# A change to a kernel

A Trainium2 kernel in Tile for eight cores. Each change is traced through the code before it is run; then its result is given, and at the end why.

## The inputs

From the reference program:

~~~python
kernel_name = 'mk_seq_preln_d1_jaxref_r4_45ac32'
~~~

The reference program's inputs, by name, type and shape, before any split over the cores:

~~~text
L0_attn_x: bfloat16 [2, 2048, 256]
L0_attn_W_B: bfloat16 [16, 256]
L0_attn_W_C: bfloat16 [16, 256]
L0_attn_W_dt1: bfloat16 [64, 256]
L0_attn_W_dt2: bfloat16 [256, 64]
L0_attn_b_dt2: bfloat16 [256]
L0_attn_log_A: bfloat16 [256, 16]
L0_attn_D_skip: bfloat16 [256]
L0_ffn_Wr: bfloat16 [256, 8]
L0_ffn_br: bfloat16 [8]
L0_ffn_W1: bfloat16 [8, 256, 1024]
L0_ffn_b1: bfloat16 [8, 1024]
L0_ffn_W2: bfloat16 [8, 1024, 256]
L0_ffn_b2: bfloat16 [8, 256]
~~~

## The kernel

This version passes the check below. Lines that stand in the diff are not repeated here, as marked.

~~~python
from contextlib import ExitStack
import concourse.bass as bass
import concourse.tile as tile
from concourse import mybir
A = mybir.ActivationFunctionType
OP = mybir.AluOpType
AX = mybir.AxisListType
F32 = mybir.dt.float32
F16 = mybir.dt.float16
BF = mybir.dt.bfloat16
PSUM = bass.MemoryType.PSUM
GROUP = [list(range(8))]
A2A = "R P S F -> S P R F"
T, D, N, R, E, H = 2048, 256, 16, 64, 8, 1024
NB = 4
TB = T // NB
KB = TB // 128
CAP = 128
QUARTER = ("core_b", "hbm")
def input_shard_spec():
    return {
        "L0_attn_x": ("core_a", None, None),
        "L0_attn_W_dt2": (QUARTER, None),
        "L0_attn_b_dt2": (QUARTER,),
        "L0_attn_log_A": (QUARTER, None),
        "L0_attn_D_skip": (QUARTER,),
    }
def bc(ap, axis, n):
    v = ap.unsqueeze(axis)
    return v.broadcast_to([n if i == axis else d for i, d in enumerate(v.shape)])
def kernel(tc, ins, outs):
    nc = tc.nc
    out = outs[0]
    x = ins["L0_attn_x"]
    V, S, G, PE = nc.vector, nc.scalar, nc.gpsimd, nc.tensor
    with (
        tc.tile_pool(name="const", bufs=1) as cp,
        tc.tile_pool(name="wts", bufs=1) as wp,
        tc.tile_pool(name="keep", bufs=1) as kp,
    ):
        xt = [kp.tile([128, KB, D], BF, name=f"xt{j}") for j in range(NB)]
        xo = [kp.tile([128, KB, 64], BF, name=f"xo{j}") for j in range(NB)]
        wst = cp.tile([96, D], BF, name="wst")
        wd2 = cp.tile([64, R], BF, name="wd2")
        la = cp.tile([128, N], BF, name="la")
        lat = cp.tile([8, 128], BF, name="lat")
        wd2T = cp.tile([65, 128], BF, name="wd2T")
        dsk = cp.tile([64, 1], BF, name="dsk")
        logA = ins["L0_attn_log_A"]
        S.preload_act_table_set("natural_log_exp_and_others")
        xsrc = x[0, :, :].rearrange("(j k p) d -> j p k d", j=NB, p=128)
        nc.sync.dma_start(out=xt[0][:, 0:2], in_=xsrc[0][:, 0:2])
        nc.sync.dma_start(out=xt[0][:, 2:4], in_=xsrc[0][:, 2:4])
        nc.scalar.dma_start(out=wst[0:16, :], in_=ins["L0_attn_W_B"][:, :])
        nc.scalar.dma_start(out=wst[16:32, :], in_=ins["L0_attn_W_C"][:, :])
        nc.scalar.dma_start(out=wst[32:96, :], in_=ins["L0_attn_W_dt1"][:, :])
        nc.scalar.dma_start(out=wd2[:], in_=ins["L0_attn_W_dt2"][:, :])
        nc.scalar.dma_start(out=xt[1][:], in_=xsrc[1])
        pid = nc.sync.partition_id()
        dq = pid % 4
        def load_xo(j):
            src = x[0, j * TB:(j + 1) * TB, bass.ds(dq * 64, 64)].rearrange("(k p) d -> p k d", p=128)
            nc.sync.dma_start(out=xo[j][:], in_=src)
        load_xo(0)
        nc.sync.dma_start(out=wd2T[64:65, 0:64], in_=ins["L0_attn_b_dt2"][None, :])
        nc.sync.dma_start(out=wd2T[64:65, 64:128], in_=ins["L0_attn_b_dt2"][None, :])
        nc.sync.dma_start(out=lat[:], in_=logA[:, :].flatten().rearrange("(i p) -> i p", p=128))
        nc.sync.dma_start(out=dsk[:], in_=ins["L0_attn_D_skip"][:].unsqueeze(1))
        load_xo(1)
        ones = cp.tile([128, 128], F32, name="ones")
        idf = cp.tile([128, 128], F32, name="idf")
        G.memset(ones[:], 1.0)
        G.affine_select(out=idf[:], in_=ones[:], compare_op=OP.is_equal, fill=0.0, base=0,
                        pattern=[[-1, 128]], channel_multiplier=1)
        idb = cp.tile([128, 128], BF, name="idb")
        idh = cp.tile([128, 128], F16, name="idh")
        nidh = cp.tile([128, 128], F16, name="nidh")
        G.dma_start(out=la[0:64, :], in_=logA[:, :])
        G.dma_start(out=la[64:128, :], in_=logA[:, :])
        G.tensor_copy(idb[:], idf[:])
        G.tensor_copy(idh[:], idf[:])
        G.tensor_scalar(nidh[:], idf[:], -1.0, None, OP.mult)
        eps = cp.tile([128, 1], F32, name="eps")
        V.memset(eps[:], 1e-5)
        wbr = cp.tile([128, 2, 128], BF, name="wbr")
        wcr = cp.tile([128, 2, 128], BF, name="wcr")
        wd1T = cp.tile([128, 2, R], BF, name="wd1T")
        selA = cp.tile([128, 64, N], F16, name="selA")
        ysel = cp.tile([128, 8, 128], F16, name="ysel")
        ninv = cp.tile([128, 128], F16, name="ninv")
        d1 = [kp.tile([65, TB], BF, name=f"d1{j}") for j in range(2)]
        for j in range(2):
            V.memset(d1[j][64:65, :], 1.0)
        V.memset(ysel[:], 0.0)
        V.memset(ninv[:], 0.0)
        w_all = [kp.tile([128, 2 + T], F16, name=f"w_all{i}") for i in range(8)]
        for i in range(8):
            G.memset(w_all[i][:, 0:2], 0.0)
        xd = [kp.tile([128, TB], F16, name=f"xd{j}") for j in range(2)]
# ... lines 100 to 116 stand in the diff
        with (
            tc.tile_pool(name="wk", bufs=2) as wk,
            tc.tile_pool(name="hot", bufs=4) as hot,
            tc.tile_pool(name="ptp", bufs=1, space=PSUM) as ptp,
            tc.tile_pool(name="pdw", bufs=2, space=PSUM) as pdw,
# ... lines 122 to 127 stand in the diff
                    PE.transpose(p[:, k, :], wst[:, k * 128:(k + 1) * 128], idb[0:96, 0:96])
                S.copy(wd1T[:], p[:, :, 32:96])
                for k in range(2):
# ... lines 131 to 137 stand in the diff
            nA = cp.tile([128, N], F32, name="nA")
            inv = cp.tile([64, N], F32, name="inv")
            Ap = cp.tile([128, 8], F32, name="Ap")
            d8 = cp.tile([128, 8], F32, name="d8")
            def wprep2():
                S.activation(Aq[:], la[:], A.Exp)
                G.tensor_scalar(nA[:], Aq[:], -1.0, None, OP.mult)
                for h in range(2):
# ... lines 146 to 152 stand in the diff
                V.reciprocal(Ap[:], Ap[:])
                V.tensor_reduce(d8[:], idf[:].rearrange("p (a n) -> p a n", n=N), AX.X, OP.add)
                for i in range(8):
                    G.tensor_scalar(ysel[:, i, 8 * i:8 * i + 8], d8[:], Ap[:, i:i + 1], None, OP.mult)
# ... lines 157 to 163 stand in the diff
            def p0(j, ks):
                B = blk[j]
                if ks[0] == 0:
                    B["st"] = wk.tile([128, KB, 6], F32, name="st")
                    B["mv"] = wk.tile([128, KB, 2], F32, name="mv")
                for k in ks:
                    V.bn_stats(B["st"][:, k], xt[j][:, k])
                for k in ks:
                    V.bn_aggr(B["mv"][:, k], B["st"][:, k])
            def p1(j):
                B = blk[j]
                B["rs"] = rs = wk.tile([128, KB], F32, name="rs")
                B["nm"] = nm = wk.tile([128, KB], F32, name="nm")
                S.activation(rs[:], B["mv"][:, :, 1], A.Ln, bias=eps[:])
                S.activation(rs[:], rs[:], A.Exp, scale=-0.5)
                V.scalar_tensor_tensor(nm[:], B["mv"][:, :, 0], -1.0, rs[:], OP.mult, OP.mult)
            def p2(j):
                B = blk[j]
                B["xn"] = wk.tile([128, KB, D], F16, name="xn")
                B["xon"] = wk.tile([128, KB, 64], F16, name="xon")
                rs, nm = B["rs"], B["nm"]
                for k in range(KB):
                    (V if j < 2 else G).tensor_scalar(B["xon"][:, k], xo[j][:, k], rs[:, k:k + 1], nm[:, k:k + 1],
                                                      OP.mult, OP.add)
                for k in range(KB):
                    if j < 2:
                        V.tensor_scalar(B["xn"][:, k], xt[j][:, k], rs[:, k:k + 1], nm[:, k:k + 1], OP.mult, OP.add)
                    else:
# ... lines 192 to 198 stand in the diff
                S.copy(B["xoT"][:], po[:])
                B["xrep"] = wk.tile([128, 8, TB], F16, name="xrep")
                for i in range(8):
                    nc.sync.dma_start(out=B["xrep"][:, i], in_=bc(B["xoT"][8 * i:8 * i + 8, :], 1, 16))
                pt = ptp.tile([128, 2, TB], F16, name="pt", tag="tp")
                for h in range(2):
                    for k in range(KB):
                        PE.transpose(pt[:, h, k * 128:(k + 1) * 128], B["xn"][:, k, h * 128:(h + 1) * 128], idh[:])
                B["xnT"] = wk.tile([128, 2, TB], F16, name="xnT")
                for h in range(2):
                    (V.tensor_copy if j == 0 and h else S.copy)(B["xnT"][:, h], pt[:, h])
            def loads(j):
                if j + 2 < NB:
# ... lines 212 to 234 stand in the diff
                (V.tensor_copy if j == 0 and name == "Br" else S.copy)(B[name][:], pb[:])
            def p5(j):
                B = blk[j]
                pr = ptp.tile([128, TB], F32, name="pr", tag="tp")
                PE.matmul(pr[:], wd2T[:], B["d1"][:], start=True, stop=True)
                B["xd"] = xd[j % 2]
                ab = wk.tile([128, TB], F32, name="ab")
                S.activation(ab[64:128], pr[64:128], A.Abs)
                S.activation(ab[64:128], ab[64:128], A.Exp, scale=-1.0)
                S.activation(B["xd"][64:128], ab[64:128], A.Ln, bias=1.0)
                S.activation(B["xd"][0:64], pr[0:64], A.Relu)
            def p7(j):
                B = blk[j]
                CB = wk.tile([128, TB], F16, name="CB")
                (V if j == 0 else G).tensor_tensor(CB[:], B["Br"][:], B["Cr"][:], OP.mult)
                B["CB"] = CB
            def p8(j):
                B = blk[j]
                pc = ptp.tile([128, TB], F32, name="pc", tag="tp")
                PE.matmul(pc[:], ninv[:], B["CB"][:], start=True, stop=True)
                B["m"] = wk.tile([64, TB], F16, name="m")
                V.scalar_tensor_tensor(B["m"][:], pc[0:64], dsk[:], B["xoT"][:], OP.add, OP.mult)
            stp = [dict() for _ in range(8 * NB)]
# ... lines 258 to 274 stand in the diff
                j, i = divmod(s, 8)
                g = wk.tile([128, TB], F16, name=f"g{i}")
                stp[s]["g"] = g
                V.tensor_tensor_scan(g[:], stp[s]["pw"][:], stp[s]["a"][:],
                                     0.0 if j == 0 else stp[s - 8]["g"][:, TB - 1:TB], OP.add, OP.mult)
            def st_q(s):
                j, i = divmod(s, 8)
                stp[s]["q"] = hot.tile([128, TB], F16, name="q")
                (G if i in (2, 5) else V).tensor_tensor(stp[s]["q"][:], stp[s]["g"][:], blk[j]["Cr"][:], OP.mult)
            def st_y(s):
                j, i = divmod(s, 8)
                if i == 0:
# ... lines 287 to 293 stand in the diff
            def fin(j):
                B = blk[j]
                snd = wk.tile([64, 8, 64], F16, name="snd")
                S.copy(snd[:].rearrange("p a b -> p (a b)"), B["py"][0:64, :])
                B["snd"] = snd
            def open_a2a(j):
                B = blk[j]
                B["rcv"] = wk.tile([64, 8, 64], F16, name="rcv")
                B["ccx"] = tc.collective(replica_groups=GROUP, shared_outs=[B["rcv"][:]], sems=1)
                B["cc"] = B["ccx"].__enter__()
            def send_a2a(j):
                B = blk[j]
                inc = B["cc"].remote_dma_broadcast_einops(B["rcv"][:], B["snd"][:], remote_sem=B["cc"].sems[0],
                                                          rearrange=A2A)
                B["cc"].wait_inc(B["cc"].sems[0], inc, acquire=[B["rcv"][:]])
# ... lines 309 to 355 stand in the diff
            for j in range(NB):
                o = 8 * j
                if j:
                    n = [o + k for k in (-14, -13, -12, -11, -10, -9, -8, -7, -6, -5, -3, -8)]
                    if j == 1:
                        n = [-1, -1, -1, -1, 0, 1, 2, 2, 3, 4, 5, 2]
                    at(n[0], p0, j, [0, 1])
                    at(n[1], p0, j, [2, 3])
                    at(n[2], p1, j)
                    at(n[3], p2, j)
                    at(n[4], p3, j)
                    at(n[5], p4, j)
                    at(n[6], proj, j, wbr, "Br")
                    at(n[7], p5, j)
                    at(n[8], proj, j, wcr, "Cr")
                    at(n[9], p7, j)
# ... lines 372 to 408 stand in the diff
                for off, f in stages:
                    if max(0, off) <= s + off < NS:
                        f(s + off)
                for f in todo.get(s, []):
                    f()
        with (
# ... lines 415 to 448 stand in the diff
                V.tensor_copy(ohT[0:8], po2[:])
                pcn = pr1.tile([128, E], F32, name="pcn")
                for j in range(NB):
# ... lines 452 to 458 stand in the diff
            y = mk.tile([128, NB, D], F32, name="y")
            def gather(cc, j):
                V.tensor_copy(yb[j][:], y[:, j])
                inc = cc.remote_dma_broadcast_einops(ev[j][:], yb[j][:], remote_sem=cc.sems[j],
                                                     repeat="R p f -> S p R f")
                cc.wait_inc(cc.sems[j], inc, acquire=[ev[j][:]])
                for b in range(2):
# ... lines 466 to 487 stand in the diff
                    drow = mw.tile([128, NB * 128], F16, name="drow")
                    S.copy(drow[:], pdr[:].rearrange("p a b -> p (a b)"))
# ... lines 490 to 503 stand in the diff
                        for hb in range(8):
                            for k in range(2):
                                PE.matmul(ph[:, hb], w1[:, e, k, hb * 128:(hb + 1) * 128], xs[:, k, e * CAP:(e + 1) * CAP],
                                          start=k == 0, stop=False)
                            PE.matmul(ph[:, hb], b1p[:, hb * 128:(hb + 1) * 128], selb[:, e, 0:CAP], start=False, stop=True)
                        hg = mw.tile([128, 8, CAP], BF, name="hg")
                        S.activation(hg[:], ph[:], A.Gelu)
                        pys = pg.tile([128, D], F32, name="pys", bufs=1)
                        for hb in range(8):
                            PE.matmul(pys[:], hg[:, hb], w2[:, e, hb], start=hb == 0, stop=hb == 7)
                        V.tensor_copy(ys[:, e], pys[:])
                    for j in range(NB):
                        pu = pg.tile([128, D], F32, name="pu", bufs=1)
                        for e in range(E):
                            PE.matmul(pu[:], permT[:, e, j * 128:(j + 1) * 128], ys[:, e], start=e == 0,
                                      stop=(rd > 0 and e == E - 1))
                        if rd == 0:
                            PE.matmul(pu[:], ohT[:, j], b2p[:], start=False, stop=True)
                            V.tensor_tensor(y[:, j], pu[:], x1[:, j], OP.add)
                        else:
                            V.tensor_tensor(y[:, j], pu[:], y[:, j], OP.add)
            with tc.collective(replica_groups=GROUP, shared_outs=[e[:] for e in ev], sems=NB) as cc:
                moe_round(0)
                for j in range(NB):
                    gather(cc, j)
~~~

## The check

Each version is built for the chip and then run in the instruction-level simulator with its race detector on. The run must end, and the outputs must be finite and agree with the reference within bounds. A version can fail by a data race, a semaphore race, a deadlock, NaN or inf, wrong values, a read of memory that it has not written, or a refusal by the build. The simulator fills memory that was never written with NaN and refuses most reads of bytes that still belong to an earlier tile. Tile gives a tile its slot at its first write; tiles of one tag take their slots in the order in which the code first writes them, while other ready work may be reordered; a deadlock over slots is found when the kernel is built.

## Change 1, to the kernel above

~~~diff
--- before.py
+++ after.py
@@ -100,17 +100,28 @@
         x1 = kp.tile([128, NB, D], F32, name="x1")
         xn2 = kp.tile([128, NB, D], F16, name="xn2")
         oh = kp.tile([128, NB, E], F16, name="oh")
-        wr = cp.tile([128, 2, E], BF, name="wr")
-        wrf = cp.tile([128, 2, E], F32, name="wrf")
+        mf = kp.tile([128, NB], F32, name="mf")
+        dst = kp.tile([128, NB], F32, name="dst")
+        rank = kp.tile([128, NB], F32, name="rank")
+        dest = kp.tile([128, NB], F32, name="dest")
+        perm = [kp.tile([128, E * CAP], F16, name=f"perm{j}") for j in range(NB)]
+        xs = kp.tile([128, 2, E * CAP], BF, name="xs")
+        wr = cp.tile([64, 4, E], BF, name="wr")
+        nws = cp.tile([128, E], F32, name="nws")
         brb = cp.tile([128, E], BF, name="brb")
         iota8 = cp.tile([128, E], F32, name="iota8")
-        G.iota(iota8[:], pattern=[[1, E]], base=0, channel_multiplier=0, allow_small_or_imprecise_dtypes=True)
+        iotaE = cp.tile([128, E], F16, name="iotaE")
+        iot = cp.tile([128, E * CAP], F16, name="iot")
+        iop = cp.tile([128, E], F32, name="iop")
+        tri = cp.tile([128, 128], F16, name="tri")
+        onh = cp.tile([128, 128], F16, name="onh")
+        onb = cp.tile([64, 128], BF, name="onb")
+        selb = cp.tile([128, E, 128], BF, name="selb")
+        ohT = cp.tile([128, NB, 128], BF, name="ohT")
         w1 = wp.tile([128, E, 2, H], BF, name="w1")
         w2 = wp.tile([128, E, 8, D], BF, name="w2")
         b1p = wp.tile([128, H], BF, name="b1p")
         b2p = wp.tile([128, D], BF, name="b2p")
-        G.memset(b1p[:], 0.0)
-        G.memset(b2p[:], 0.0)
         def load_expert(e):
             nc.sync.dma_start(out=w1[:, e], in_=ins["L0_ffn_W1"][e].rearrange("(k p) h -> p k h", p=128))
             nc.sync.dma_start(out=w2[:, e], in_=ins["L0_ffn_W2"][e].rearrange("(k p) d -> p k d", p=128))
@@ -122,6 +133,31 @@
             ExitStack() as sched,
         ):
             sched.enter_context(tc.manual_schedule())
+            def warm(n):
+                pwm = ptp.tile([128, 512], F32, name="pwm", tag="py")
+                for _ in range(n):
+                    PE.matmul(pwm[:], ysel[:, 0], ysel[:, 0:4].rearrange("p a b -> p (a b)"), start=True, stop=True)
+            def late_consts():
+                io = dict(channel_multiplier=0, base=0, allow_small_or_imprecise_dtypes=True)
+                G.iota(iota8[:], pattern=[[1, E]], **io)
+                G.iota(iotaE[:], pattern=[[1, E]], **io)
+                G.memset(onh[:], 1.0)
+                G.memset(onb[:], 1.0)
+                G.affine_select(out=tri[:], in_=onh[:], compare_op=OP.is_gt, fill=0.0, base=0,
+                                pattern=[[1, 128]], channel_multiplier=-1)
+                G.iota(iot[:], pattern=[[1, E * CAP]], **io)
+                G.iota(iop[:], pattern=[[CAP, E]], base=0, channel_multiplier=1, allow_small_or_imprecise_dtypes=True)
+            def late_consts2():
+                G.memset(b1p[:], 0.0)
+                G.memset(b2p[:], 0.0)
+                G.memset(ohT[:], 0.0)
+                nc.sync.dma_start(out=b1p[0:8, :], in_=ins["L0_ffn_b1"][:, :])
+                nc.sync.dma_start(out=b2p[0:8, :], in_=ins["L0_ffn_b2"][:, :])
+                G.tensor_copy(selb[:], bc(idf[:, 0:8], 2, 128))
+                pws = ptp.tile([128, E], F32, name="pws", tag="rt")
+                for q in range(4):
+                    PE.matmul(pws[:], onb[:], wr[:, q], start=q == 0, stop=q == 3)
+                S.activation(nws[:], pws[:], A.Copy, scale=-1.0)
             def wprep1():
                 p = ptp.tile([128, 2, 96], BF, name="pw", tag="tp")
                 for k in range(2):
@@ -131,7 +167,7 @@
                     S.copy(wbr[:, k].rearrange("p (r n) -> p r n", n=N), bc(p[:, k, 0:16], 1, 8))
                 for k in range(2):
                     S.copy(wcr[:, k].rearrange("p (r n) -> p r n", n=N), bc(p[:, k, 16:32], 1, 8))
-                p = ptp.tile([64, 64], BF, name="pw2", tag="pj", bufs=2)
+                p = ptp.tile([64, 64], BF, name="pw2", tag="pj")
                 PE.transpose(p[:], wd2[:], idb[0:64, 0:64])
                 S.copy(wd2T[0:64, 0:128].rearrange("p (a r) -> p a r", a=2), bc(p[:], 1, 2))
             Aq = cp.tile([128, N], F32, name="Aq")
@@ -146,7 +182,7 @@
                     o = slice(64 * h, 64 * h + 64)
                     G.tensor_tensor(selA[o], bc(idf[o, o], 2, N), bc(nA[o], 1, 64), OP.mult)
             def wprep3():
-                p = ptp.tile([128, 8], BF, name="pw4", tag="py")
+                p = ptp.tile([128, 8], BF, name="pw4", tag="tp")
                 PE.transpose(p[:], lat[:], idb[0:8, 0:8])
                 S.activation(Ap[:], p[:], A.Exp)
                 V.tensor_scalar(Ap[:], Ap[:], -1.0, 1e-8, OP.mult, OP.add)
@@ -157,7 +193,7 @@
                 V.tensor_scalar(inv[:], Aq[0:64], -1.0, 1e-8, OP.mult, OP.add)
                 V.reciprocal(inv[:], inv[:])
                 V.tensor_scalar(inv[:], inv[:], -1.0, None, OP.mult)
-                p = ptp.tile([16, 64], F32, name="pw3", tag="py")
+                p = ptp.tile([16, 64], F32, name="pw3", tag="tp")
                 PE.transpose(p[:], inv[:], idf[0:64, 0:64])
                 S.copy(ninv[0:16, 0:64], p[:])
             blk = [dict() for _ in range(NB)]
@@ -192,7 +228,7 @@
                         S.activation(B["xn"][:, k], xt[j][:, k], A.Identity, bias=nm[:, k:k + 1], scale=rs[:, k:k + 1])
             def p3(j):
                 B = blk[j]
-                po = ptp.tile([64, TB], F16, name="po", tag="pj", bufs=2)
+                po = ptp.tile([64, TB], F16, name="po", tag="pj")
                 for k in range(KB):
                     PE.transpose(po[:, k * 128:(k + 1) * 128], B["xon"][:, k], idh[:])
                 B["xoT"] = wk.tile([64, TB], F16, name="xoT")
@@ -212,23 +248,20 @@
                     nc.sync.dma_start(out=xt[j + 2][:], in_=xsrc[j + 2])
                     load_xo(j + 2)
                 if j == 0:
-                    nc.sync.dma_start(out=wr[:], in_=ins["L0_ffn_Wr"][:, :].rearrange("(k p) e -> p k e", p=128))
+                    nc.sync.dma_start(out=wr[:], in_=ins["L0_ffn_Wr"][:, :].rearrange("(q c) e -> c q e", c=64))
                     nc.sync.dma_start(out=brb[:], in_=ins["L0_ffn_br"][:].partition_broadcast(128))
-                    nc.sync.dma_start(out=b1p[0:8, :], in_=ins["L0_ffn_b1"][:, :])
-                    nc.sync.dma_start(out=b2p[0:8, :], in_=ins["L0_ffn_b2"][:, :])
-                    V.tensor_copy(wrf[:], wr[:])
                 load_expert(2 * j)
                 load_expert(2 * j + 1)
             def p4(j):
                 B = blk[j]
-                pd = ptp.tile([64, TB], F32, name="pd", tag="pj", bufs=2)
+                pd = ptp.tile([64, TB], F32, name="pd", tag="pj")
                 for k in range(2):
                     PE.matmul(pd[:], wd1T[:, k], B["xnT"][:, k], start=k == 0, stop=k == 1)
                 B["d1"] = d1[j % 2]
                 S.copy(B["d1"][0:64], pd[:])
             def proj(j, wsrc, name):
                 B = blk[j]
-                pb = ptp.tile([128, TB], F32, name="pb", tag="pj", bufs=2)
+                pb = ptp.tile([128, TB], F32, name="pb", tag="pj")
                 for k in range(2):
                     PE.matmul(pb[:], wsrc[:, k], B["xnT"][:, k], start=k == 0, stop=k == 1)
                 B[name] = wk.tile([128, TB], F16, name=name)
@@ -258,17 +291,17 @@
             def st_w(s):
                 j, i = divmod(s, 8)
                 o = 2 + j * TB
-                (V if s < 4 else G).tensor_tensor(w_all[i][:, o:o + TB], blk[j]["xrep"][:, i], blk[j]["Br"][:], OP.mult)
+                (V if s < 2 else G).tensor_tensor(w_all[i][:, o:o + TB], blk[j]["xrep"][:, i], blk[j]["Br"][:], OP.mult)
             def st_pa(s):
                 j, i = divmod(s, 8)
-                pa = pdw.tile([128, TB], F32, name="pa")
+                pa = pdw.tile([128, TB], F32, name="pa", tag="pa")
                 PE.matmul(pa[:], selA[:, 8 * i:8 * i + 8, :].rearrange("p a n -> p (a n)"), blk[j]["xd"][:], start=True, stop=True)
                 stp[s]["a"] = hot.tile([128, TB], F32, name="a")
                 S.activation(stp[s]["a"][:], pa[:], A.Exp)
             def st_dw(s):
                 j, i = divmod(s, 8)
                 o = 2 + j * TB
-                stp[s]["pw"] = pw = pdw.tile([128, TB], F32, name="pw")
+                stp[s]["pw"] = pw = pdw.tile([128, TB], F32, name="pw", tag="pw")
                 PE.matmul(pw[:], idh[:], w_all[i][:, o:o + TB], start=True, stop=False)
                 PE.matmul(pw[:], nidh[:], w_all[i][:, o - 1:o - 1 + TB], start=False, stop=True)
             def st_scan(s):
@@ -287,7 +320,7 @@
                     blk[j]["py"] = ptp.tile([128, TB], F32, name="py", tag="py")
                 py = blk[j]["py"]
                 PE.matmul(py[:], ysel[:, i], stp[s]["q"][:], start=i == 0, stop=i == 7)
-                if i == 0:
+                if i == 3:
                     for k in range(KB):
                         PE.matmul(py[0:64, k * 128:(k + 1) * 128], xo[j][:, k], idb[:], start=False, stop=False, skip_group_check=True)
                     PE.matmul(py[:], idh[0:64, :], blk[j]["m"][:], start=False, stop=False)
@@ -309,47 +342,69 @@
                 B["ccx"].__exit__(None, None, None)
             def r0(j):
                 B = blk[j]
+                B["px"] = px = ptp.tile([128, D], F16, name="px", tag="rt")
+                B["pl"] = pl = ptp.tile([128, E], F32, name="pl", tag="tp")
                 rp = wk.tile([64, 4, 2, 64], F16, name="rp")
                 V.tensor_copy(rp[:], B["rcv"][:].rearrange("p (b q) t -> p q b t", q=4))
-                px = ptp.tile([128, D], F16, name="px", tag="tp")
-                for c in range(4):
-                    PE.transpose(px[:, c * 64:(c + 1) * 64], rp[:, c].rearrange("p b t -> p (b t)"), idh[0:64, 0:64])
-                S.copy(x1[:, j], px[:])
-            def r1(j):
-                B = blk[j]
+                for q in range(4):
+                    PE.transpose(px[:, q * 64:(q + 1) * 64], rp[:, q].rearrange("p b t -> p (b t)"), idh[0:64, 0:64])
+                for q in range(4):
+                    PE.matmul(pl[:], rp[:, q].rearrange("p b t -> p (b t)"), wr[:, q], start=q == 0, stop=q == 3)
                 st2 = wk.tile([128, 6], F32, name="st2")
                 B["mv2"] = mv2 = wk.tile([128, 2], F32, name="mv2")
+                V.bn_stats(st2[:], px[:])
+                V.bn_aggr(mv2[:], st2[:])
+            def r1(j):
+                B = blk[j]
                 B["rs2"] = rs2 = wk.tile([128, 1], F32, name="rs2")
-                V.bn_stats(st2[:], x1[:, j])
-                V.bn_aggr(mv2[:], st2[:])
-                S.activation(rs2[:], mv2[:, 1:2], A.Ln, bias=eps[:])
+                S.activation(rs2[:], B["mv2"][:, 1:2], A.Ln, bias=eps[:])
                 S.activation(rs2[:], rs2[:], A.Exp, scale=-0.5)
+                S.copy(x1[:, j], B["px"][:])
+                B["t1"] = t1 = wk.tile([128, E], F32, name="t1")
+                V.scalar_tensor_tensor(t1[:], nws[:], B["mv2"][:, 0:1], B["pl"][:], OP.mult, OP.add)
             def r2(j):
                 B = blk[j]
-                B["xf"] = xf = wk.tile([128, D], F32, name="xf")
-                V.tensor_scalar(xf[:], x1[:, j], B["mv2"][:, 0:1], B["rs2"][:], OP.subtract, OP.mult)
-                S.copy(xn2[:, j], xf[:])
-                pf = ptp.tile([128, 2, 128], F32, name="pf", tag="tp")
-                for k in range(2):
-                    PE.transpose(pf[:, k], xf[:, k * 128:(k + 1) * 128], idf[:])
-                B["xfT"] = wk.tile([128, 2, 128], F32, name="xfT")
-                S.copy(B["xfT"][:], pf[:])
-            def r3(j):
-                B = blk[j]
-                pl = ptp.tile([128, E], F32, name="pl", tag="tp")
-                for k in range(2):
-                    PE.matmul(pl[:], B["xfT"][:, k], wrf[:, k], start=k == 0, stop=k == 1)
                 lg = wk.tile([128, E], F32, name="lg")
-                V.tensor_tensor(lg[:], pl[:], brb[:], OP.add)
+                V.scalar_tensor_tensor(lg[:], B["t1"][:], B["rs2"][:], brb[:], OP.mult, OP.add)
+                G.tensor_scalar(xn2[:, j], x1[:, j], B["mv2"][:, 0:1], B["rs2"][:], OP.subtract, OP.mult)
                 mx = wk.tile([128, 8], F32, name="mx")
                 mi = wk.tile([128, 8], mybir.dt.uint32, name="mi")
                 V.max(mx[:], lg[:])
                 V.max_index(mi[:], mx[:], lg[:])
-                mf = wk.tile([128, 1], F32, name="mf")
-                V.tensor_copy(mf[:], mi[:, 0:1])
-                V.tensor_scalar(oh[:, j], iota8[:], mf[:], None, OP.is_equal)
-            def route(j):
-                return [lambda: r0(j), lambda: r1(j), lambda: r2(j), lambda: r3(j)]
+                V.tensor_copy(mf[:, j:j + 1], mi[:, 0:1])
+                V.tensor_scalar(oh[:, j], iota8[:], mf[:, j:j + 1], None, OP.is_equal)
+            def r3(j):
+                B = blk[j]
+                pp = ptp.tile([128, E], F32, name="pp", tag="rt")
+                PE.matmul(pp[:], onh[:], iotaE[:], start=True, stop=False)
+                for k in range(j):
+                    PE.matmul(pp[:], onh[:], oh[:, k], start=False, stop=False)
+                PE.matmul(pp[:], tri[:], oh[:, j], start=False, stop=True)
+                tmp = wk.tile([128, E], F32, name="tmp")
+                c = slice(j, j + 1)
+                V.scalar_tensor_tensor(tmp[:], pp[:], 1.0, oh[:, j], OP.mult, OP.mult, accum_out=dst[:, c])
+                V.scalar_tensor_tensor(rank[:, c], mf[:, c], float(-CAP), dst[:, c], OP.mult, OP.add)
+                over = wk.tile([128, 1], F32, name="over")
+                V.tensor_scalar(over[:], rank[:, c], float(CAP), -4096.0, OP.is_ge, OP.mult)
+                V.tensor_tensor(dest[:, c], over[:], dst[:, c], OP.add)
+            def r4(j):
+                V.tensor_scalar(perm[j][:], iot[:], dest[:, j:j + 1], None, OP.is_equal)
+            pxs = {}
+            def x_early():
+                for s in range(2):
+                    for h in range(2):
+                        pxs[s, h] = p = pdw.tile([128, 512], F32, name=f"pxs{s}{h}", tag="pa" if s == 0 else "pw")
+                        for j in range(NB - 1):
+                            PE.matmul(p[:], xn2[:, j, h * 128:(h + 1) * 128], perm[j][:, s * 512:(s + 1) * 512],
+                                      start=j == 0, stop=False)
+            def x_last():
+                j = NB - 1
+                for s in range(2):
+                    for h in range(2):
+                        PE.matmul(pxs[s, h][:], xn2[:, j, h * 128:(h + 1) * 128], perm[j][:, s * 512:(s + 1) * 512],
+                                  start=False, stop=True)
+                    for h in range(2):
+                        (S.copy if h else V.tensor_copy)(xs[:, h, s * 512:(s + 1) * 512], pxs[s, h][:])
             todo = {}
             def at(s, f, *args):
                 todo.setdefault(s, []).append(lambda: f(*args))
@@ -372,37 +427,45 @@
                     at(n[10], p8, j)
                     at(n[11], loads, j)
                 at(o + 4, open_a2a, j)
-                at(o + 10, fin, j)
-                at(o + 11, send_a2a, j)
-                at(o + 14, r0, j)
-                at(o + 15, r1, j)
-                at(o + 16, r2, j)
-                at(o + 17, r3, j)
+                at(o + 9, fin, j)
+                at(o + 10, send_a2a, j)
+                if j == NB - 1:
+                    at(o + 10, x_early)
+                    at(o + 16, x_last)
+                at(o + 11, r0, j)
+                at(o + 12, r1, j)
+                at(o + 13, r2, j)
+                at(o + 14, r3, j)
+                at(o + 15, r4, j)
+            at(6, late_consts)
+            at(7, late_consts2)
             NS = 8 * NB
-            stages = ((3, st_w), (2, st_pa), (1, st_dw), (0, st_scan), (-1, st_q), (-3, st_y))
+            stages = ((3, st_w), (2, st_pa), (1, st_dw), (0, st_scan), (-1, st_q), (-2, st_y))
             p0(0, [0, 1])
             p0(0, [2, 3])
+            warm(6)
+            p0(1, [0, 1])
+            p1(0)
             wprep1()
             wprep2()
-            p1(0)
+            warm(4)
             p2(0)
             p3(0)
+            p0(1, [2, 3])
             p4(0)
-            p0(1, [0, 1])
-            p0(1, [2, 3])
+            p1(1)
+            p2(1)
             proj(0, wbr, "Br")
             p5(0)
             st_w(0)
             st_w(1)
-            p1(1)
-            p2(1)
             st_pa(0)
             st_dw(0)
             st_pa(1)
             st_w(2)
             proj(0, wcr, "Cr")
-            wprep3()
             loads(0)
+            at(0, wprep3)
             todo.setdefault(1, []).extend([lambda: p7(0)])
             todo.setdefault(2, []).extend([lambda: p8(0)])
             for s in range(0, NS + 18):
@@ -415,34 +478,8 @@
             tc.tile_pool(name="mk", bufs=1) as mk,
             tc.tile_pool(name="mw", bufs=2) as mw,
         ):
-            iot = mk.tile([128, E * CAP], F16, name="iot")
-            G.iota(iot[:], pattern=[[1, E * CAP]], base=0, channel_multiplier=0, allow_small_or_imprecise_dtypes=True)
-            iop = mk.tile([128, E], F32, name="iop")
-            G.iota(iop[:], pattern=[[CAP, E]], base=0, channel_multiplier=1, allow_small_or_imprecise_dtypes=True)
-            ebase = mk.tile([128, E], F32, name="ebase")
-            G.iota(ebase[:], pattern=[[CAP, E]], base=0, channel_multiplier=0, allow_small_or_imprecise_dtypes=True)
-            tri = mk.tile([128, 128], F16, name="tri")
-            onh = mk.tile([128, 128], F16, name="onh")
-            V.memset(onh[:], 1.0)
-            G.affine_select(out=tri[:], in_=onh[:], compare_op=OP.is_gt, fill=0.0, base=0,
-                            pattern=[[1, 128]], channel_multiplier=-1)
-            selb = mk.tile([128, E, 128], BF, name="selb")
-            V.tensor_copy(selb[:], bc(idf[:, 0:8], 2, 128))
-            pos = mk.tile([128, NB, E], F32, name="pos")
-            rank = mk.tile([128, NB], F32, name="rank")
-            eb = mk.tile([128, NB], F32, name="eb")
-            ohT = mk.tile([128, NB, 128], BF, name="ohT")
-            V.memset(ohT[:], 0.0)
+            cmi = mk.tile([128, 1], mybir.dt.int32, name="cmi")
             with tc.tile_pool(name="pr1", bufs=1, space=PSUM) as pr1:
-                pp = pr1.tile([128, NB, E], F32, name="pp")
-                for j in range(NB):
-                    for k in range(j + 1):
-                        PE.matmul(pp[:, j], tri[:] if k == j else onh[:], oh[:, k], start=k == 0, stop=k == j)
-                tmp = mk.tile([128, NB, E], F32, name="tmp")
-                V.tensor_tensor(tmp[:], pp[:], oh[:], OP.mult)
-                V.tensor_reduce(rank[:], tmp[:], AX.X, OP.add)
-                V.tensor_tensor(tmp[:], bc(ebase[:], 1, NB), oh[:], OP.mult)
-                V.tensor_reduce(eb[:], tmp[:], AX.X, OP.add)
                 po2 = pr1.tile([8, NB, 128], F16, name="po2")
                 for j in range(NB):
                     PE.transpose(po2[:, j], oh[:, j], idh[:])
@@ -452,7 +489,6 @@
                     PE.matmul(pcn[:], onh[:], oh[:, j], start=j == 0, stop=j == NB - 1)
                 cmx = mk.tile([128, 1], F32, name="cmx")
                 V.tensor_reduce(cmx[:], pcn[:], AX.X, OP.max)
-                cmi = mk.tile([128, 1], mybir.dt.int32, name="cmi")
                 V.tensor_copy(cmi[:], cmx[:])
             yb = [mk.tile([128, D], BF, name=f"yb{j}") for j in range(NB)]
             ev = [mk.tile([128, 8, D], BF, name=f"ev{j}") for j in range(NB)]
@@ -466,22 +502,19 @@
                     dst = out[b, j * TB:(j + 1) * TB, :].rearrange("(r i) d -> i r d", r=8)
                     (nc.sync if b else nc.scalar).dma_start(out=dst, in_=ev[j][b * 64:(b + 1) * 64])
             def moe_round(rd):
-                dest = mw.tile([128, NB], F32, name="dest")
-                ok = mw.tile([128, NB], F32, name="ok")
-                rr = mw.tile([128, NB], F32, name="rr")
-                V.tensor_scalar(rr[:], rank[:], float(-rd * CAP), None, OP.add)
-                V.tensor_scalar(ok[:], rr[:], 0.0, None, OP.is_lt)
-                V.tensor_scalar(dest[:], rr[:], float(CAP), None, OP.is_ge)
-                V.tensor_tensor(ok[:], ok[:], dest[:], OP.add)
-                V.tensor_tensor(dest[:], rr[:], eb[:], OP.add)
-                V.scalar_tensor_tensor(dest[:], ok[:], -4096.0, dest[:], OP.mult, OP.add)
-                V.tensor_scalar(dest[:], dest[:], -1.0, None, OP.max)
+                if rd:
+                    a = mw.tile([128, NB], F32, name="a")
+                    V.tensor_scalar(rank[:], rank[:], float(-CAP), None, OP.add)
+                    V.tensor_scalar(dst[:], dst[:], float(-CAP), None, OP.add)
+                    V.tensor_scalar(a[:], rank[:], 0.0, -4096.0, OP.is_lt, OP.mult)
+                    V.tensor_tensor(dest[:], a[:], dst[:], OP.add)
+                    V.tensor_scalar(a[:], rank[:], float(CAP), -4096.0, OP.is_ge, OP.mult)
+                    V.tensor_tensor(dest[:], a[:], dest[:], OP.add)
+                    for j in range(NB):
+                        V.tensor_scalar(perm[j][:], iot[:], dest[:, j:j + 1], None, OP.is_equal)
                 with tc.tile_pool(name=f"pg{rd}", bufs=2, space=PSUM) as pg:
-                    perm = mw.tile([128, NB, E * CAP], F16, name="perm", bufs=1)
-                    for j in range(NB):
-                        V.tensor_scalar(perm[:, j], iot[:], dest[:, j:j + 1], None, OP.is_equal)
                     db = mw.tile([128, NB, 128], F16, name="db")
-                    V.tensor_copy(db[:], bc(dest[:], 2, 128))
+                    V.tensor_scalar(db[:], bc(dest[:], 2, 128), -1.0, None, OP.max)
                     pdr = pg.tile([128, NB, 128], F32, name="pdr", bufs=1)
                     for j in range(NB):
                         PE.matmul(pdr[:, j], db[:, j], idh[:], start=True, stop=True)
@@ -490,14 +523,14 @@
                     permT = mw.tile([128, E, NB * 128], F16, name="permT", bufs=1)
                     for e in range(E):
                         V.tensor_scalar(permT[:, e], drow[:], iop[:, e:e + 1], None, OP.is_equal)
-                    xs = mw.tile([128, 2, E * CAP], BF, name="xs")
-                    for s in range(E * CAP // 512):
-                        for h in range(2):
-                            pxs = pg.tile([128, 512], F32, name="pxs", bufs=1)
-                            for j in range(NB):
-                                PE.matmul(pxs[:], xn2[:, j, h * 128:(h + 1) * 128], perm[:, j, s * 512:(s + 1) * 512],
-                                          start=j == 0, stop=j == NB - 1)
-                            (S.copy if h else V.tensor_copy)(xs[:, h, s * 512:(s + 1) * 512], pxs[:])
+                    if rd:
+                        for s in range(E * CAP // 512):
+                            for h in range(2):
+                                px = pg.tile([128, 512], F32, name="px", bufs=1)
+                                for j in range(NB):
+                                    PE.matmul(px[:], xn2[:, j, h * 128:(h + 1) * 128], perm[j][:, s * 512:(s + 1) * 512],
+                                              start=j == 0, stop=j == NB - 1)
+                                (S.copy if h else V.tensor_copy)(xs[:, h, s * 512:(s + 1) * 512], px[:])
                     ys = mw.tile([128, E, D], F16, name="ys")
                     for e in range(E):
                         ph = pg.tile([128, 8, CAP], F32, name="ph")
~~~

### Trace

1. Hunks in order.
   - Hunk 1: `kp` gains `mf, dst, rank, dest, perm0..3, xs`. `cp` gains `nws, iotaE, iot, iop, tri, onh, onb, selb, ohT`. `wr` becomes [64,4,E] and `wrf` goes. The `b1p`/`b2p` memsets move.
   - Hunk 2: `warm` (tag py), `late_consts`, `late_consts2` (tag rt).
   - Hunks 3-7: `pj` drops to one buffer, and `pw4`/`pw3` move from py to tp. `loads(0)` loads `wr` by quarters.
   - Hunks 8-9: `st_w` engine split, explicit pa/pw tags, and the `m` matmul in `py` at i == 3.
   - Hunk 10: the router works from `px` (rt) and `pl` (tp). `r4`, `x_early` and `x_last` are new, and `r3` has a new body.
   - Hunk 11: offsets, `st_y` at -2, prologue order.
   - Hunks 12-15: the MoE phase reuses the early constants, `perm` and `xs`.

2. PSUM: do eight banks suffice in the first phase? `ptp` has tags tp, pj, py and rt with one buffer each, so 4 banks. The largest is `pt`, 2*512*2 = 2048 B, one bank. `pdw` has pa and pw with two each, so 4. The total is 8 of 8, closed by `pj` losing its `bufs=2`.

3. Can `pl` (tp) or `px` (rt) block its tag? `r0(j)` runs at 8j+11 and `r1(j)` at 8j+12. For j=0, tp is next used by `p8(2)` at 16-3 = 13, after `r1(0)`. For j=1, `p8(3)` is at 21 and `r1(1)` at 20. `p3(3)` at 14 and `p5(3)` at 17 lie between `r1(0)` at 12 and `r0(1)` at 19. On rt: `pws` at 7, `px` at 11-12, `pp` at 14, next `px` at 19. No cycle there.

4. `x_early` runs at 34 and needs both slots of pa and both of pw. `st_pa(31)` runs at 29, `st_dw(31)` at 30 and `st_scan(31)` at 31, so all are free. `perm[2]` is written by `r4(2)` at 31. `x_last` at 40 follows `r4(3)` at 39, and `range(0, NS + 18)` reaches 49.

5. Writers before readers. `warm` reads `ysel` after `V.memset(ysel[:], 0.0)`. `wprep3` at step 0 fills `ysel` and `ninv`, ahead of `st_y(0)` and `p8(0)`, both at step 2. `m` of block 0 (step 2) is read by `st_y(3)` at step 5. `nws` at 7 precedes `r1(0)` at 12, and `iota8`, `onh`, `tri` and `iot` at 6 precede `r2(0)` at 13. Missing `at(-1, ...)` work for block 1 is called explicitly: `p0(1, ...)`, `p1(1)`, `p2(1)`.

6. Router arithmetic. Feature d = 64q + c in both `px` and `wr`. `nws` = -colsum(W); `t1 = nws*mean + pl`; `lg = t1*rs + brb`. This equals the normalised product. F16 `rp` with BF `wr` is a mix of the same kind as `wd1T` with `xnT`. `t1` has one PSUM input, `pl`, which the Trainium skill's PSUM page allows for VectorE.

7. Ranks. `onh` by `iotaE` gives 128e, then counts of earlier blocks and `tri` add the rank. `dst` is 128e + rank, assuming `accum_out` sums; the Trainium skill does not say which reduction this form uses. Overflow: 1407 - 4096 is negative, so `iot` (0..1023) never matches. `V.tensor_scalar(db[:], ..., -1.0, None, OP.max)` keeps F16 exact. The local `dst` in `gather` does not shadow the one in `moe_round`.

8. SBUF: do the moved tiles fit beside `wk` and `hot`? Bytes per partition, padded to 32. `kp`: xt 8192, xo 2048, d1 2048, w_all 8*4128 = 33024, xd 2048, x1 4096, xn2 2048, oh 64, four small ones 128, perm 4*2048 = 8192, xs 4096. Sum 65984.

9. `cp`: wst 512, wd2 128, la 32, lat 256, wd2T 256, dsk 32, ones and idf 1024, three identities 768, eps 32, wbr and wcr 1024, wd1T 256, selA 2048, ysel 2048, ninv 256, wr 64, nws/brb/iota8/iotaE 128, iot 2048, iop 32, tri/onh/onb 768, selb 2048, ohT 1024, Aq/nA/inv 192, Ap/d8 64. Sum 15040. `wp`: 32768 + 32768 + 2048 + 512 = 68096.

10. `wk`, one slot: st 96, mv/rs/nm 96, xn 2048, xon 512, xoT 1024, xrep 8192, xnT 2048, ab 2048, Br/Cr/CB/m 4096, g0..g7 8192, snd/rcv/rp 3072, and nine small tiles (st2, mv2, rs2, t1, lg, mx, mi, tmp, over) 288. Sum 31712; with `bufs=2`, 63424. `hot`: (2048 + 1024)*4 = 12288.

11. Total: 65984 + 15040 + 68096 + 63424 + 12288 = 224832 B. The Trainium skill's SBUF page gives 224 KiB active less 16 KiB of DMA-descriptor scratch, about 208 KiB = 212992 B. The excess is 11840 B.

12. Is the count itself at fault? The same sum for the passing version: `kp` 53568, `cp` 9088, `wp` 68096, `wk` 67392 (with `xf`, `xfT` and the old `mf`), `hot` 12288. That is 210432 B, 2560 B under the limit, so the method agrees with the passing kernel. The change frees about 4 KiB in `wk` and adds about 18 KiB to pools that stay open. All five pools are open together inside the first `with`, so no release helps.

13. Later phase: `pg` still names its PSUM tiles with `bufs=1` where needed, and `xs` and `perm` leave `mw`. No other fault was found there.

14. Weighing: schedule, PSUM slots and arithmetic hold as printed. The space excess is certain on every schedule and is met before any run. The forecast is that the build refuses the kernel for lack of SBUF; the remaining doubt is whether the builder really withholds the full 16 KiB of scratch.

Verdict before the run: the build refuses it (chance of passing: 14 in 100).

### Result

The version was refused by the build.

~~~text
ValueError: Not enough space for pool "hot" with 12 kb per partition, max_allocated=0 in MemoryType.SB. There was 0.28125 kb per partition left
Pool allocated at kernel.py:151
~~~

## Trying a fix

Step 11 found this: its overflow is 11840 B; the message gives 12288 B for "hot" against 0.28125 kb, 288 B, left: 12000 B short. Two alternating `xt` tiles and single buffers for short-lived `wk` tiles supply that and keep every moved constant.

~~~diff
--- before.py
+++ after.py
@@ -39,5 +39,5 @@
         tc.tile_pool(name="keep", bufs=1) as kp,
     ):
-        xt = [kp.tile([128, KB, D], BF, name=f"xt{j}") for j in range(NB)]
+        xt = [kp.tile([128, KB, D], BF, name=f"xt{j}") for j in range(2)] * 2
         xo = [kp.tile([128, KB, 64], BF, name=f"xo{j}") for j in range(NB)]
         wst = cp.tile([96, D], BF, name="wst")
@@ -216,6 +216,6 @@
             def p2(j):
                 B = blk[j]
-                B["xn"] = wk.tile([128, KB, D], F16, name="xn")
-                B["xon"] = wk.tile([128, KB, 64], F16, name="xon")
+                B["xn"] = wk.tile([128, KB, D], F16, name="xn", bufs=1)
+                B["xon"] = wk.tile([128, KB, 64], F16, name="xon", bufs=1)
                 rs, nm = B["rs"], B["nm"]
                 for k in range(KB):
@@ -241,5 +241,5 @@
                     for k in range(KB):
                         PE.transpose(pt[:, h, k * 128:(k + 1) * 128], B["xn"][:, k, h * 128:(h + 1) * 128], idh[:])
-                B["xnT"] = wk.tile([128, 2, TB], F16, name="xnT")
+                B["xnT"] = wk.tile([128, 2, TB], F16, name="xnT", bufs=1)
                 for h in range(2):
                     (V.tensor_copy if j == 0 and h else S.copy)(B["xnT"][:, h], pt[:, h])
@@ -272,5 +272,5 @@
                 PE.matmul(pr[:], wd2T[:], B["d1"][:], start=True, stop=True)
                 B["xd"] = xd[j % 2]
-                ab = wk.tile([128, TB], F32, name="ab")
+                ab = wk.tile([128, TB], F32, name="ab", bufs=1)
                 S.activation(ab[64:128], pr[64:128], A.Abs)
                 S.activation(ab[64:128], ab[64:128], A.Exp, scale=-1.0)
@@ -279,5 +279,5 @@
             def p7(j):
                 B = blk[j]
-                CB = wk.tile([128, TB], F16, name="CB")
+                CB = wk.tile([128, TB], F16, name="CB", bufs=1)
                 (V if j == 0 else G).tensor_tensor(CB[:], B["Br"][:], B["Cr"][:], OP.mult)
                 B["CB"] = CB
@@ -345,5 +345,5 @@
                 B["px"] = px = ptp.tile([128, D], F16, name="px", tag="rt")
                 B["pl"] = pl = ptp.tile([128, E], F32, name="pl", tag="tp")
-                rp = wk.tile([64, 4, 2, 64], F16, name="rp")
+                rp = wk.tile([64, 4, 2, 64], F16, name="rp", bufs=1)
                 V.tensor_copy(rp[:], B["rcv"][:].rearrange("p (b q) t -> p q b t", q=4))
                 for q in range(4):
~~~

The patch frees 4096 (`xt`), 6144 (`xn`, `xnT`, `ab`), 2048 (`CB`, `rp`) and 512 (`xon`): 12800 B, 800 over the shortage. `loads(0)` and `loads(1)` follow `p2(0)` and `p2(1)`, and each single-buffered tile has its last reader before its next writer in program order, so no slot cycle follows. The remaining risk is a second fault in the router or its `accum_out`, which the refusal hid. Chance of passing: 76 in 100.

The patched version passed the check.

The run confirms that the patched version fits SBUF and that no fault behind the refusal shows in the check; it was not run on a chip. The patch cures the fault. It gives up overlap: the loads of `xt[2]` and `xt[3]` now wait for the last reads of `xt[0]` and `xt[1]`, and six `wk` tiles lose their second buffer. No part of the patch was run alone, but without any one of its changed lines except that of `xon` the total would again fall short.

## Why change 1 failed

All pools open together must fit in one partition; the message shows this rule at work when `hot` is opened. The roughly 208 KiB usable comes from the Trainium skill's SBUF page.

Before the change, `iot`, `tri`, `onh`, `selb`, `ohT`, `perm` and `xs` lived in `mk` and `mw`. Those pools open only after `wk` and `hot` have closed, so their bytes were never added to the working pools.

On a chip. The build refuses this version, so no program exists and nothing reaches a chip.

The trace in hindsight. The forecast was right. Steps 8 to 10 and the total in step 11 decided it, by adding every open pool.

Step 11's "The excess is 11840 B" is false, as the try's cause shows. The listed tiles recount to 212544 B before `hot`, which would leave 448 B of 212992 B, not 288 B. The other 160 B are in no printed tile.

Step 12's "2560 B under the limit" is false by the same 160 B if they stood in that version too: likely 2400 B.

The result settles step 14's doubt: the builder's limit lies within 160 B of 212992 B, so the 16 KiB scratch is withheld. Step 7's `accum_out` sum was an assumption that the refusal could not test. The patched version keeps that line and its outputs agree with the reference, which bears the assumption out in the check.

To carry over. When a change adds tiles to a pool, or moves them into one that stays open beside a large working pool, add up all pools open together, padded per tile and times `bufs`, against about 208 KiB per partition on trn2.
